# A change to a kernel

A Trainium2 kernel in Tile. Each change is traced through the code before it is run; then its result is given, and at the end why.

## The inputs

From the reference program:

~~~python
kernel_name = 'mk_gnn_resnorm_d2_gnn_r8_e5a633'
~~~

The reference program's inputs, by name, type and shape:

~~~text
x: float32 [6250, 256]
src: int32 [100000]
dst: int32 [100000]
L0_gnn_weight: float32 [512, 256]
L0_gnn_bias: float32 [256]
L1_gnn_W_gc: float32 [256, 256]
L1_gnn_b_gc: float32 [256]
L1_gnn_W_res: float32 [256, 256]
L1_gnn_b_res: float32 [256]
L1_gnn_Wg: float32 [256, 64]
L1_gnn_bg: float32 [64]
L1_gnn_w1: float32 [64, 256, 512]
L1_gnn_b1: float32 [64, 512]
L1_gnn_w2: float32 [64, 512, 256]
L1_gnn_b2: float32 [64, 256]
L1_gnn_gamma: float32 [256]
L1_gnn_beta: float32 [256]
~~~

## The kernel

This version passes the check below. Parts that the changes do not touch are left out, as marked.

~~~python
from contextlib import ExitStack
import concourse.bass as bass
import concourse.tile as tile
from concourse import mybir
from concourse.bass import ds
from concourse.masks import make_identity
from concourse._compat import with_exitstack
F32 = mybir.dt.float32
F16 = mybir.dt.float16
BF16 = mybir.dt.bfloat16
I32 = mybir.dt.int32
AF = mybir.ActivationFunctionType
OP = mybir.AluOpType
AX = mybir.AxisListType
PSUM = bass.MemoryType.PSUM
DRAM = bass.MemoryType.DRAM
P = 128
N = 6250
D = 256
E = 100000
H = 512
NEXP = 64
CAP = 1024
EPS = 1e-5
NT = (N + P - 1) // P
NCH = (E + P - 1) // P
ETAIL = E - (NCH - 1) * P
NPAD = NT * P
ACH, DCH = 200, 264
DENSE, EDGE, MORE = 448, 384, 368
ND = (EDGE + MORE + P - 1) // P
DWIN = 10
DMAXG = 8
NACC = NPAD + P
WROWS = 2 * P
NWIDE = NEXP + (2 * N - NEXP * (P + 1)) // WROWS
BPE = CAP // P
NBLK = NEXP * BPE
WSTATIC = 28
NSTATIC = 44
RB = 7
OHB = 4
RBUF = (4, 6)
SECOND = {"x1": 2, "pT": 1, "t2": 2, "pB": 1, "pC": 1}
DX = D + NEXP
LAYER = {"xw": 3, "xb": 3, "po": 2, "o": 5, "rv": 2, "h3": 2}
FIRST = 64
OUTSIDE = float(1 << 20)
def rows(t):
    return min(P, N - t * P)
def edge_groups(c0, c1, width, most):
    groups = []
    while c0 < c1:
# ... lines 54 to 63 left out
AGRP = edge_groups(0, ACH, DWIN, DMAXG)
DGRP = AGRP + edge_groups(ACH, DCH, DWIN, DMAXG)
FINE = 24
GGRP = edge_groups(DCH, NCH - FINE, P, 16) + edge_groups(NCH - FINE, NCH, P, 4)
AT_ONCE = max(i for i, (_, g) in enumerate(GGRP) if g >= 7)
# ... lines 69 to 81 left out
TLAST, GNEED = tile_groups()
NG = NCH - DCH
class Steps:
    def __init__(self):
        self.now, self.queue, self.n = 0, [], 0
    def after(self, steps, fn):
        self.n += 1
        self.queue.append((self.now + steps, self.n, fn))
    def advance(self):
        self.now += 1
        while True:
            due = sorted((q for q in self.queue if q[0] <= self.now), key=lambda q: q[:2])
            if not due:
                return
            self.queue.remove(due[0])
            due[0][2]()
    def drain(self):
        while self.queue:
            self.advance()
class Track:
    def __init__(self, items, begin, end):
        self.items, self.n, self.done, self.begin, self.end = iter(items), len(items), 0, begin, end
    def at(self, step):
        due = self.n if step >= self.end else self.n * max(0, step + 1 - self.begin) // (self.end - self.begin)
        while self.done < due:
            next(self.items)()
            self.done += 1
# ... lines 109 to 131 left out
):
    nc = tc.nc
    def inclusive_sums(pool, start, n, tag):
        cur, step = start, 1
        while step < n:
            nxt = pool.tile([P, n], F32, name=f"{tag}_{step}")
            nc.vector.tensor_copy(nxt[:, :step], cur[:, :step])
            nc.vector.tensor_add(nxt[:, step:], cur[:, step:], cur[:, : n - step])
            cur, step = nxt, 2 * step
        return cur
    def ceil_div_p(pool, res, v, shape, tag):
        i = pool.tile(shape, I32, name=f"{tag}_i")
        nc.vector.tensor_scalar(i, v, float(P - 1), None, op0=OP.add)
        nc.vector.tensor_single_scalar(i, i, 7, op=OP.arith_shift_right)
        nc.vector.tensor_copy(res, i)
    dram = ctx.enter_context(tc.tile_pool(name="dram", bufs=1, space=DRAM))
    const = ctx.enter_context(tc.tile_pool(name="const", bufs=1))
    x3_rows = dram.tile([NPAD, 3, D], BF16, name="x3_rows")
    xw_rows = dram.tile([NPAD, D], F32, name="xw_rows")
    h3_rows = dram.tile([NPAD, 2, 3, P], BF16, name="h3_rows")
    x1_rows = dram.tile([NPAD, D], F32, name="x1_rows")
    xx_tok = dram.tile([NPAD, D], F32, name="xx_tok")
    core = dram.tile([2 * NPAD, D], F32, name="core")
    ident = const.tile([P, P], F32, name="ident")
    make_identity(nc, ident)
    iota_p = const.tile([P, 1], F32, name="iota_p")
    nc.gpsimd.iota(iota_p, pattern=[[0, 1]], base=0, channel_multiplier=1,
                   allow_small_or_imprecise_dtypes=True)
    iota_row = const.tile([P, P], F32, name="iota_row")
    nc.gpsimd.iota(iota_row, pattern=[[1, P]], base=0, channel_multiplier=0,
                   allow_small_or_imprecise_dtypes=True)
    eps_col = const.tile([P, 1], F32, name="eps_col")
    nc.vector.memset(eps_col, EPS)
    ones = const.tile([P, P], F32, name="ones")
    nc.vector.memset(ones, 1.0)
    gpctx = ExitStack()
    gp = gpctx.enter_context(tc.tile_pool(name="gp", bufs=1, side="right"))
    acc = gp.tile([P, 2, NACC], F32, name="acc")
    deg = gp.tile([P, NT], F32, name="deg")
    hist = gp.tile([P, NT], F32, name="hist")
    rsq_in = gp.tile([P, NT], F32, name="rsq_in")
    keep = gpctx.enter_context(tc.tile_pool(name="keep", bufs=1, side="right"))
    sound = keep.tile([P, 1], F32, name="sound")
    doubt = keep.tile([P, 1], F32, name="doubt")
    with ExitStack() as gctx:
        ep = gctx.enter_context(tc.tile_pool(name="ep", bufs=1))
        src_i = ep.tile([P, NCH], I32, name="src_i")
        nc.sync.dma_start(src_i, src_t)
        adj_pool = gctx.enter_context(tc.tile_pool(name="adj_pool", bufs=1))
        adj_a = adj_pool.tile([P, NT, DENSE], BF16, name="adj_a")
        adj_b = adj_pool.tile([P, NT, MORE], BF16, name="adj_b")
        ep1ctx = ExitStack()
        ep1 = ep1ctx.enter_context(tc.tile_pool(name="ep1", bufs=1))
        iota_h = ep1.tile([P, DWIN * NT], F16, name="iota_h")
        iota_bf = ep.tile([P, P], BF16, name="iota_bf")
        iota_lo = ep.tile([P, P, OHB], BF16, name="iota_lo")
        iota_hi = ep1.tile([P, NT, OHB], BF16, name="iota_hi")
# ... lines 189 to 196 left out
        ones_bf = ep.tile([P, 1], BF16, name="ones_bf")
        nc.vector.memset(ones_bf, 1.0)
        bias0_b = ep1.tile([P, D], F32, name="bias0_b")
        nc.scalar.dma_start(bias0_b, bass.AP(tensor=L0_gnn_bias.tensor, offset=L0_gnn_bias.offset,
                                             ap=[[0, P], [1, D]]))
        w0 = ep1.tile([P, 4, D], F32, name="w0")
        nc.scalar.dma_start(w0, L0_gnn_weight.rearrange("(k p) n -> p k n", p=P))
        rel = ep.tile([P, NCH], F32, name="rel")
        ngp = (NG + OHB - 1) // OHB * OHB
        near = ep.tile([P, ngp], BF16, name="near")
        nlh = (NCH + OHB - 1) // OHB * OHB
        lo = ep1.tile([P, nlh], BF16, name="lo")
        hi = ep1.tile([P, nlh], BF16, name="hi")
        ng = len(DGRP) + len(GGRP)
        base_i = ep.tile([1, ng], I32, name="base_i")
        wlo = ep1.tile([P, ng], F32, name="wlo")
        whi = ep1.tile([P, ng], F32, name="whi")
        extra = ep.tile([1, 2], I32, name="extra")
        nothing = ep1.tile([P, 512], F32, name="nothing")
# ... lines 216 to 224 left out
        with tc.tile_pool(name="pl", bufs=1) as pl, tc.tile_pool(name="pps", bufs=1, space=PSUM) as pps:
            dst_i = pl.tile([P, NCH], I32, name="dst_i")
            nc.sync.dma_start(dst_i, dst_t)
            dst_f = pl.tile([P, NCH], F32, name="dst_f")
            need = pl.tile([P, len(GGRP)], F32, name="need")
# ... lines 230 to 236 left out
            upmost = pl.tile([P, P], F32, name="upmost")
            nc.vector.tensor_scalar(upmost, ones, iota_p, None, op0=OP.is_gt)
            nc.vector.tensor_copy(dst_f, dst_i)
            pfirst = pps.tile([P, 2, 512], F32, name="pfirst")
# ... lines 241 to 244 left out
            first = pl.tile([P, NCH], F32, name="first")
            nc.vector.tensor_copy(first.rearrange("p (k c) -> p k c", k=2), pfirst[:, :, :half])
            base = pl.tile([P, NCH], F32, name="base")
            late = pl.tile([P, DCH], F32, name="late")
# ... lines 249 to 255 left out
            gbase = pl.tile([P, ng], F32, name="gbase")
            of_gathered = [r for r in runs if r[0] >= len(DGRP)]
            of_counted = [r for r in runs if r[0] < len(DGRP)]
            def bases(some):
                for i, c0, col, g, n in some:
                    gv = first[:, c0 : c0 + n * g].rearrange("p (n g) -> p n g", g=g)
                    nc.vector.tensor_copy(base[:, col : col + n * g].rearrange("p (n g) -> p n g", g=g),
                                          gv[:, :, 0:1].to_broadcast([P, n, g]))
            def group_bases(some):
                for i, c0, col, g, n in some:
                    nc.vector.tensor_copy(gbase[:, i : i + n],
                                          base[:, col : col + n * g].rearrange("p (n g) -> p g n", g=g)[:, 0, :])
# ... lines 268 to 270 left out
            wdst = pl.tile([P, ng], I32, name="wdst")
            wtmp = pl.tile([P, ng], I32, name="wtmp")
# ... lines 273 to 283 left out
            bad = pl.tile([P, 4], F32, name="bad")
            least = pl.tile([P, len(DGRP)], F32, name="least")
# ... lines 286 to 295 left out
            out_w = pl.tile([P, NCH], F32, name="out_w")
# ... lines 297 to 299 left out
            real = pl.tile([P, 1], F32, name="real")
# ... lines 301 to 306 left out
            hi_i = pl.tile([P, NCH], I32, name="hi_i")
# ... lines 308 to 311 left out
            lo_i = pl.tile([P, NCH], I32, name="lo_i")
# ... lines 313 to 322 left out
        def gather_rows(r, table, index):
            nc.gpsimd.indirect_dma_start(out=r, out_offset=None, in_=table,
                                         in_offset=bass.IndirectOffsetOnAxis(ap=index, axis=0))
        def group_sums(steps, sums, pt, j, turned=None, lag=(3, 5)):
            def turn():
                for h in range(2):
                    nc.tensor.transpose(pt[:, h, :], sums[:, h * P : (h + 1) * P], ident)
                if turned is not None:
                    turned()
            def add():
                b = nc.vector.value_load(base_i[0:1, j : j + 1], min_val=0, max_val=N - 1)
                a = acc[:, :, ds(b, P)]
                nc.vector.tensor_add(a, a, pt)
            steps.after(lag[0], turn)
            steps.after(lag[1], add)
        def near4(pool, c0):
            oh = pool.tile([P, P, OHB], BF16, name="oh4")
            nc.vector.tensor_tensor(oh, iota_lo, near[:, None, c0 : c0 + OHB].to_broadcast([P, P, OHB]), op=OP.is_equal)
            return oh
        def dense_product(steps, psd, parts, side, windows):
            pd = {(h, w): psd.tile([P, b - a], F32, name=f"pd{h}{w}") for h in range(2) for w, (_, a, b, _) in enumerate(windows)}
            nxt = []
            def one(t, half):
                while half == 0 and len(nxt) < 3 and t + len(nxt) < NT:
                    nxt.append(parts(t + len(nxt)))
                x3 = nxt[0]
                for k in range(3 * half, 3 * half + 3):
                    s, h = divmod(k, 2)
                    for w, (adj, a, b, _) in enumerate(windows):
                        nc.tensor.matmul(pd[h, w], side(x3, s, h), adj[:, t, a:b], start=(t == 0 and s == 0),
                                         stop=(t == NT - 1 and s == 2))
                if half:
                    nxt.pop(0)
            def add():
                for (h, w), v in pd.items():
                    _, a, b, to = windows[w]
                    to = acc[:, h, to : to + b - a]
                    nc.vector.tensor_add(to, to, v)
            return [lambda t=t, k=k: one(t, k) for t in range(NT) for k in range(2)] + [lambda: steps.after(1, add)]
        def clear_sums():
            with tc.For_i(0, trips[1], 1) as t:
                one = ones[:, None, :].to_broadcast([P, 2, P])
                nc.vector.tensor_sub(acc[:, :, ds(t * P, P)], one, one)
        def any_order(table, counts):
            with ExitStack() as c:
                wk = c.enter_context(tc.tile_pool(name="wkx", bufs=2))
                ps = c.enter_context(tc.tile_pool(name="psx", bufs=2, space=PSUM))
                with tc.For_i(0, trips[0], 1) as ch:
                    si = wk.tile([P, 1], I32, name="si")
                    nc.vector.tensor_copy(si, src_i[:, ds(ch, 1)])
                    di = wk.tile([P, 1], I32, name="di")
                    nc.sync.dma_start(di, dst_t[:, ds(ch, 1)])
                    to = wk.tile([P, 1], F32, name="to")
                    nc.vector.tensor_copy(to, di)
                    if counts:
                        r = wk.tile([P, D], F32, name="r")
                        gather_rows(r, table, si[:, 0:1])
                    else:
                        r3 = wk.tile([P, 2, 3, P], BF16, name="r3")
                        gather_rows(r3.rearrange("p h s c -> p (h s c)"), table.rearrange("n h s c -> n (h s c)"),
                                    si[:, 0:1])
                        r = wk.tile([P, D], F32, name="r")
# ... lines 385 to 388 left out
                    for w0_ in range(0, NPAD, P):
                        tw = wk.tile([P, 1], F32, name="tw")
                        nc.vector.tensor_scalar(tw, to, float(-w0_), None, op0=OP.add)
                        oh = wk.tile([P, P], F32, name="ohx")
                        nc.vector.tensor_scalar(oh, iota_row, tw, None, op0=OP.is_equal)
                        px = ps.tile([P, 2, P], F32, name="px")
# ... lines 395 to 398 left out
                        if counts:
                            pc = ps.tile([P, NT], F32, name="pc")
# ... lines 401 to 406 left out
        def held(free, name):
            while not free[name]:
                yield 1
            free[name] -= 1
        def layer1(wk, ps, row, agg, rdeg, rsq_out, free, used=None, ready=None, begin=None):
            yield from held(free, "xw")
            xw = wk.tile([P, D], F32, name="xw", bufs=LAYER["xw"])
# ... lines 414 to 416 left out
            xb = wk.tile([P, D], F32, name="xb", bufs=LAYER["xb"])
# ... lines 418 to 424 left out
            po = ps.tile([P, D], F32, name="po1", bufs=LAYER["po"])
# ... lines 426 to 431 left out
            o = wk.tile([P, D], F32, name="o", bufs=LAYER["o"])
# ... lines 433 to 437 left out
            sm = wk.tile([P, 2], F32, name="sm", bufs=6)
            ss, sd = sm[:, 0:1], sm[:, 1:2]
            junk = wk.tile([P, D], F32, name="junk", bufs=2)
# ... lines 441 to 446 left out
            bn = wk.tile([P, 6], F32, name="bn", bufs=4)
            nc.vector.bn_stats(bn, o)
            mv = wk.tile([P, 2], F32, name="mv", bufs=4)
# ... lines 450 to 459 left out
            h3 = wk.tile([P, 2, 3, P], BF16, name="h3", bufs=LAYER["h3"])
# ... lines 461 to 465 left out
            rv = wk.tile([P, 2, P], F32, name="rv", bufs=LAYER["rv"])
            nc.vector.scalar_tensor_tensor(rv, ov, rsq_out, part[0], op0=OP.mult, op1=OP.subtract)
            free["o"] += 1
            yield 1
            nc.scalar.copy(part[1], rv)
            yield 1
            nc.vector.tensor_sub(part[2], rv, part[1])
# ... lines 473 to 476 left out
        def staged(steps, gen):
            def go():
                wait = next(gen, None)
                if wait is not None:
                    steps.after(wait, go)
            go()
        with ExitStack() as c:
            wk = c.enter_context(tc.tile_pool(name="wkg", bufs=2))
            ps1 = c.enter_context(tc.tile_pool(name="ps1", bufs=1, space=PSUM))
            ps2 = c.enter_context(tc.tile_pool(name="ps2", bufs=2, space=PSUM))
# ... lines 487 to 491 left out
            rsq_out = wk.tile([P, NT], F32, name="rsq_out", bufs=1)
            rdegs = wk.tile([P, NT], F32, name="rdegs", bufs=1)
# ... lines 494 to 497 left out
            def edge_rows(pool, ch, dt):
                oh = pool.tile([P, P], dt, name="oh")
                r = rel[:, ch : ch + 1]
                if dt == F32 and ch % 2 and ch - DCH > 12:
                    nc.vector.tensor_scalar(oh, iota_row, r, None, op0=OP.is_equal)
                else:
                    nc.scalar.activation(oh, iota_row, AF.Abs, bias=r, scale=-1.0)
                    nc.scalar.activation(oh, oh, AF.Relu, bias=ones[:, 0:1], scale=-1.0)
                return oh
            def group_end(g_, po):
                j = len(DGRP) + g_
                lag = (1, 1, 3, 5, 5, 6) if g_ < AT_ONCE else (0,) * 6
                sums = wk.tile([P, D + 1], F32, name="sums")
                pt = ps1.tile([P, 3, P], F32, name="pt")
                def turned():
                    ohw = wk.tile([P, P], F32, name="ohw", bufs=2)
                    nc.vector.tensor_scalar(ohw, iota_row, wlo[:, j : j + 1], None, op0=OP.is_equal)
                    ohn = wk.tile([P, NT], F32, name="ohn", bufs=2)
                    nc.vector.tensor_scalar(ohn, iota_row[:, :NT], whi[:, j : j + 1], sums[:, D:],
                                            op0=OP.is_equal, op1=OP.mult)
                    def count():
                        nc.tensor.matmul(pt[:, 2, :NT], ohw, ohn, start=True, stop=True)
                    if lag[0]:
                        steps.after(lag[0], count)
                    else:
                        count()
                steps.after(lag[1], lambda: nc.scalar.copy(sums, po))
                group_sums(steps, sums, pt[:, :2, :], j, turned, lag[2:4])
                steps.after(lag[4], lambda: nc.vector.tensor_add(deg, deg, pt[:, 2, :NT]))
                steps.after(lag[5], lambda: complete.__setitem__(0, g_))
            def gathered():
                ahead = 4
                ready = []
                def more_rows(ch):
                    if ch >= NCH:
                        return
                    i = ch - DCH
                    if ch < xch:
                        ready.append(edge_rows(ohf, ch, F32))
                    else:
                        if i % OHB == 0 or near_now[0] is None:
                            near_now[0] = near4(ohp, i - i % OHB)
                        ready.append(near_now[0][:, :, i % OHB])
                near_now = [None]
                with tc.tile_pool(name="stf", bufs=1, side="right") as stf, \
                        tc.tile_pool(name="ohf", bufs=6, side="right") as ohf:
                    bufs_f = [stf.tile([P, D + 1], F32, name=f"rows{i}") for i in range(7)]
# ... lines 545 to 548 left out
                    for g_, (c0, g) in enumerate(GGRP[:xgrp]):
                        po = ps2.tile([P, D + 1], F32, name="po")
# ... lines 551 to 561 left out
                for g_, (c0, g) in enumerate(GGRP):
                    if g_ < xgrp:
                        continue
                    po = ps2.tile([P, D + 1], F32, name="po")
# ... lines 566 to 577 left out
            def three(wx, t0):
                n = min(2, NT - t0)
                nodes = slice(t0 * P, (t0 + n) * P)
                xt = wx.tile([P, 2, D], F32, name="xt")
                x3 = wx.tile([P, 2, 3, D], BF16, name="x3")
                v = xt[:, :n, :]
                nc.sync.dma_start(v, x[nodes, :].rearrange("(t p) c -> p t c", p=P))
                yield 4
                nc.scalar.copy(x3[:, :n, 0, :], v)
                yield 1
                nc.vector.tensor_sub(v, v, x3[:, :n, 0, :])
                yield 1
                nc.scalar.copy(x3[:, :n, 1, :], v)
                yield 1
                nc.vector.tensor_sub(x3[:, :n, 2, :], v, x3[:, :n, 1, :])
                yield 1
                nc.sync.dma_start(x3_rows[nodes].rearrange("(t p) s c -> p t s c", p=P), x3[:, :n])
            def own(wx, psx, t):
                row = slice(t * P, (t + 1) * P)
                tt = wx.tile([P, 2, P], F32, name="tt")
                nc.sync.dma_start(tt, xtv[:, :, row])
                yield 4
                po = psx.tile([P, D], F32, name="px")
# ... lines 601 to 603 left out
                xw = wx.tile([P, D], F32, name="xwo")
                nc.scalar.copy(xw, po)
                yield 2
                nc.sync.dma_start(xw_rows[row, :], xw)
            def low_rows(ohc, c0):
                ohl = ohc.tile([P, P, OHB], BF16, name="ohl")
                nc.vector.tensor_tensor(ohl, iota_lo, lo[:, None, c0 : c0 + OHB].to_broadcast([P, P, OHB]),
                                        op=OP.is_equal)
                return ohl
            def high_rows(pool, c0):
                ohh = pool.tile([P, NT, OHB], BF16, name="ohh")
                nc.vector.tensor_tensor(ohh, iota_hi, hi[:, None, c0 : c0 + OHB].to_broadcast([P, NT, OHB]),
                                        op=OP.is_equal)
                return ohh
            ph, n_by_source = [None], [0]
            def by_source(low, high):
                nc.tensor.matmul(ph[0], low, high, start=(n_by_source[0] == 0), stop=(n_by_source[0] == NCH - 1))
                n_by_source[0] += 1
            def counts(ohc, psa):
# ... lines 623 to 626 left out
                lows, places, pa = {}, {}, [None]
                def prepare(ch):
                    if ch >= DCH:
                        return
                    if ch % OHB == 0:
                        lows[ch] = low_rows(ohc, ch), high_rows(ohc, ch)
                    oha = ohc.tile([P, NT * DWIN], BF16, name="oha", bufs=4)
                    nc.vector.tensor_scalar(oha, iota_h, rel[:, ch : ch + 1], None, op0=OP.is_equal)
                    places[ch] = oha
                def add(j, pa):
                    adj, most = (adj_a, DENSE - DWIN) if j < len(AGRP) else (adj_b, MORE - DWIN)
                    b = nc.vector.value_load(base_i[0:1, j : j + 1], min_val=0, max_val=most)
                    a = adj[:, :, ds(b, 1)]
                    nc.vector.tensor_add(a, a, pa[:, :, 0:1])
                    b = nc.scalar.value_load(base_i[0:1, j : j + 1], min_val=0, max_val=most)
                    nc.scalar.copy(adj[:, :, ds(b + 1, DWIN - 1)], pa[:, :, 1:])
                def one(ch):
                    for k in range(0, 3) if ch == 0 else (2,):
                        prepare(ch + k)
                    j, first, last = where[ch]
                    if first:
                        pa[0] = psa[0].tile([P, NT, DWIN], F32, name="pa")
                    low, high = (v[:, :, ch % OHB] for v in lows[ch - ch % OHB])
                    nc.tensor.matmul(pa[0].rearrange("p t w -> p (t w)"), low, places.pop(ch), start=first, stop=last)
                    by_source(low, high)
                    if last:
                        steps.after(2, lambda pa=pa[0]: add(j, pa))
                return [lambda ch=ch: one(ch) for ch in range(DCH)]
            def sources():
                made = {}
                def prepare(c0):
                    if c0 < NCH:
                        ohh = high_rows(ohp, c0)
                        ohs = ohp.tile([P, P, OHB], BF16, name="ohs")
                        nc.vector.tensor_tensor(ohs, iota_lo, lo[:, None, c0 : c0 + OHB].to_broadcast([P, P, OHB]),
                                                op=OP.is_equal)
                        made[c0] = ohs, ohh
                def one(c0):
                    for k in (0, 1) if c0 == DCH else (1,):
                        prepare(c0 + k * OHB)
                    ohs, ohh = made.pop(c0)
                    for k in range(min(OHB, NCH - c0)):
                        by_source(ohs[:, :, k], ohh[:, :, k])
                return [lambda c0=c0: one(c0) for c0 in range(DCH, NCH, OHB)]
            def by_destination(psg):
                pieces = [(adj_a, d, min(P, DENSE - d), d // P) for d in range(0, DENSE, P)]
                pieces += [(adj_b, d - EDGE, min(P, EDGE + MORE - d), d // P) for d in range(EDGE, EDGE + MORE, P)]
                pg = psg.tile([P, len(pieces)], F32, name="pg")
                def some(w, t0, t1):
                    adj, a, n, _ = pieces[w]
                    for t in range(t0, t1):
                        nc.tensor.matmul(pg[:n, w : w + 1], adj[:, t, a : a + n], ones_bf,
                                         start=(t == 0), stop=(t == NT - 1))
                def add():
                    for w, (_, _, n, t) in enumerate(pieces):
                        a = deg[:n, t : t + 1]
                        nc.vector.tensor_add(a, a, pg[:n, w : w + 1])
                return [lambda w=w, t0=t0: some(w, t0, min(t0 + 7, NT)) for w in range(len(pieces))
                        for t0 in range(0, NT, 7)] + [lambda: steps.after(2, add)]
            def out_degrees(ph, psf):
                nc.vector.tensor_copy(hist, ph)
                over = wk.tile([P, 2], F32, name="over", bufs=1)
# ... lines 689 to 691 left out
                pf = psf.tile([P, 1], F32, name="pf")
# ... lines 693 to 700 left out
            def first_layer(t, wl, psl):
# ... lines 702 to 705 left out
                def begin():
                    passed[0] += 1
                    nc.vector.tensor_scalar_max(rdeg, deg[:, t : t + 1], 1.0)
                    nc.vector.reciprocal(rdeg, rdeg)
                staged(steps, layer1(wl, psl, row, lambda k: acc[:, k, row], rdeg, rsq_out[:, t : t + 1], free,
                                     lambda: nc.scalar.copy(acc[:, :, row],
                                                            nothing[:, : 2 * P].rearrange("p (h c) -> p h c", h=2)),
                                     lambda: TLAST[t] <= complete[0] and passed[0] == turn, begin))
            passed = [0, 0]
            X_END, A_END, END = 44, 262, 320
            DA_END, DB_END, B_GAP = 386, 476, 3.8
            with tc.manual_schedule(engines=ordered), ExitStack() as c1:
                cx, ca, cb, hold, cd, cg = (ExitStack() for _ in range(6))
                wx3 = cx.enter_context(tc.tile_pool(name="wx3", bufs=7))
# ... lines 720 to 728 left out
                def dense(end, adj, n, to):
                    psd = cd.enter_context(tc.tile_pool(name="psd", bufs=1, space=PSUM, side="right"))
                    xd = cd.enter_context(tc.tile_pool(name="xd", bufs=4, side="right"))
                    def parts(t):
                        x3 = xd.tile([P, 3, D], BF16, name="x3d")
                        nc.sync.dma_start(x3, x3_rows[t * P : (t + 1) * P])
                        return x3
                    return Track(dense_product(steps, psd, parts, lambda x3, s, h: x3[:, s, h * P : (h + 1) * P],
                                               [(adj, 0, n, to)]), steps.now + 1, end)
                def work(i):
                    nonlocal due, wl, psl, ohp, dense_done
                    if i == X_END + 9:
                        cx.close()
                        st = c1.enter_context(tc.tile_pool(name="st", bufs=1))
                        for k in range(nbuf):
                            bufs.append(st.tile([P, 3 * D + 1], BF16, name=f"rows3{k}"))
                            nc.vector.memset(bufs[k][:, 3 * D :], 1.0)
                        ohp = c1.enter_context(tc.tile_pool(name="ohp", bufs=3))
                        psh = hold.enter_context(tc.tile_pool(name="psh", bufs=1, space=PSUM))
                        ph[0] = psh.tile([P, NT], F32, name="ph")
                        ohc = hold.enter_context(tc.tile_pool(name="ohc", bufs=3))
                        psx = ca.enter_context(tc.tile_pool(name="psx1", bufs=1, space=PSUM))
                        psa[0] = ca.enter_context(tc.tile_pool(name="psa", bufs=3, space=PSUM))
                        wx = ca.enter_context(tc.tile_pool(name="wx", bufs=3))
# ... lines 753 to 758 left out
                    if i == A_END:
                        ca.close()
                        psa[0] = cb.enter_context(tc.tile_pool(name="psb", bufs=2, space=PSUM))
                        tracks.append(dense(DA_END, adj_a, DENSE, 0))
                    if i == END:
                        cb.close()
                        with tc.tile_pool(name="psf", bufs=1, space=PSUM) as psf:
                            out_degrees(ph[0], psf)
                        hold.close()
                        wl = c1.enter_context(tc.tile_pool(name="wl", bufs=2))
                        psl = c1.enter_context(tc.tile_pool(name="psl", bufs=1, space=PSUM))
                        psg = cg.enter_context(tc.tile_pool(name="psg", bufs=1, space=PSUM))
# ... lines 771 to 790 left out
                while True:
                    work(i)
                    if i == END + 40:
                        for k, n in enumerate((NCH, NT)):
                            trips.append(nc.values_load(extra[0:1, k : k + 1], min_val=0, max_val=n))
                    if i < NG - 1:
                        next(rows_of_g)
# ... lines 798 to 809 left out
        with ExitStack() as c:
            wk = c.enter_context(tc.tile_pool(name="wkr", bufs=1))
            ps = c.enter_context(tc.tile_pool(name="psr", bufs=1, space=PSUM))
            with tc.For_i(0, trips[1], 1) as t:
                agg = wk.tile([P, 2, P], F32, name="agg")
                nc.vector.tensor_copy(agg, acc[:, :, ds(t * P, P)])
                a = acc[:, :, ds(t * P, P)]
                nc.vector.tensor_sub(a, agg, agg)
                rdeg = wk.tile([P, 2], F32, name="rdeg")
                nc.vector.tensor_copy(rdeg[:, 0:1], deg[:, ds(t, 1)])
                nc.vector.tensor_copy(rdeg[:, 1:2], hist[:, ds(t, 1)])
                nc.vector.tensor_scalar_max(rdeg, rdeg, 1.0)
                nc.scalar.activation(rdeg[:, 1:2], rdeg[:, 1:2], AF.Sqrt)
                nc.vector.reciprocal(rdeg, rdeg)
                for _ in layer1(wk, ps, ds(t * P, P), lambda k: agg[:, k, :], rdeg[:, 0:1], rdeg[:, 1:2], dict(LAYER)):
                    pass
        ep1ctx.close()
        rt = gctx.enter_context(tc.tile_pool(name="rt", bufs=1))
        keep2 = gpctx.enter_context(tc.tile_pool(name="keep2", bufs=1, side="right"))
        top = keep2.tile([P, 2, NT], F32, name="top")
        sofar = keep2.tile([P, NEXP], BF16, name="sofar")
        nc.vector.memset(sofar, 0.0)
        table = keep2.tile([P, 2, NBLK], F32, name="table")
        zero = rt.tile([P, D], F32, name="zero")
        nc.vector.memset(zero, 0.0)
        wg = rt.tile([P, 2, NEXP], F32, name="wg")
        nc.scalar.dma_start(wg, L1_gnn_Wg.rearrange("(k p) n -> p k n", p=P))
        wide = []
        for n, w in (("wres", L1_gnn_W_res), ("wgc", L1_gnn_W_gc)):
            wt = rt.tile([P, 2, DX], F32, name=n)
# ... lines 840 to 842 left out
        bcol = rt.tile([P, 2, 2], F32, name="bcol")
        for i, v in enumerate((L1_gnn_b_gc, L1_gnn_b_res)):
            nc.scalar.dma_start(bcol[:, i, :], v.rearrange("(k p) -> p k", p=P))
        bias3 = rt.tile([3, DX], BF16, name="bias3")
        def widen(wk, ps):
            for w in wide:
                for k in range(2):
                    pn = ps.tile([P, 2, P], F32, name="pT")
# ... lines 851 to 853 left out
                    wt = wk.tile([P, 2, P], F32, name="t2", bufs=SECOND["t2"])
                    nc.scalar.copy(wt, pn)
                    yield 1
                    pc = ps.tile([P, NEXP], F32, name="pC")
                    for h in range(2):
                        nc.tensor.matmul(pc, wt[:, h, :], wg[:, h, :], start=(h == 0), stop=(h == 1))
                    yield 1
                    nc.scalar.copy(w[:, k, D:], pc)
            nc.vector.tensor_add(bcol[:, 0, :], bcol[:, 0, :], bcol[:, 1, :])
            brow = [wk.tile([P, DX], F32, name="xl")[:1, :] for _ in range(2)]
# ... lines 864 to 868 left out
            pc = ps.tile([P, NEXP], F32, name="pC")
# ... lines 870 to 875 left out
            parts = wk.tile([P, 2, NBLK], BF16, name="blk", bufs=3).rearrange("p s n -> p (s n)")[:1, :]
# ... lines 877 to 883 left out
        enum = rt.tile([P, NEXP], F32, name="enum")
        nc.vector.tensor_scalar(enum, iota_row[:, :NEXP], float(-NEXP), None, op0=OP.add)
        upper = rt.tile([P, P], BF16, name="upper")
        nc.vector.tensor_scalar(upper, iota_row, iota_p, None, op0=OP.is_gt)
        full_bf = rt.tile([P, P], BF16, name="full_bf")
        nc.vector.memset(full_bf, 1.0)
        iota_b = rt.tile([P, NBLK], F16, name="iota_b")
        nc.gpsimd.iota(iota_b, pattern=[[1, NBLK]], base=1, channel_multiplier=0,
                       allow_small_or_imprecise_dtypes=True)
        tile_no = rt.tile([P, NT], F32, name="tile_no")
        nc.gpsimd.iota(tile_no, pattern=[[1, NT]], base=0, channel_multiplier=0,
                       allow_small_or_imprecise_dtypes=True)
        live = rt.tile([P, NT], F32, name="live")
        nc.vector.memset(live, 1.0)
        nc.vector.tensor_scalar(live[:, NT - 1 :], iota_p, float(rows(NT - 1)), None, op0=OP.is_lt)
        twice = rt.tile([P, 2], F32, name="twice")
        for s in range(2):
            nc.vector.tensor_scalar(twice[:, s : s + 1], iota_p, 2.0, float(s + 1), op0=OP.mult, op1=OP.add)
        def mixed(*lists):
            lists = [list(v) for v in lists]
            while any(lists):
                for v in lists:
                    if v:
                        v.pop(0)()
        def layer2(wk, ps, pq, row, agg, rsq, top_t, last, number, free, waiting, to_table, ready=None):
            vec = nc.vector
            yield from held(free, "x1")
            x1 = wk.tile([P, D], F32, name="x1", bufs=SECOND["x1"])
# ... lines 912 to 914 left out
            pn = ps.tile([P, 2, P], F32, name="pT")
# ... lines 916 to 920 left out
            t2 = wk.tile([P, 2, P], F32, name="t2", bufs=SECOND["t2"])
# ... lines 922 to 925 left out
            pr = pq.tile([P, DX], F32, name="pR")
# ... lines 927 to 931 left out
            pg = pq.tile([P, DX], F32, name="pG")
# ... lines 933 to 936 left out
            xl = wk.tile([P, DX], F32, name="xl")
# ... lines 938 to 940 left out
            sel = wk.tile([P, 2, NEXP], BF16, name="sel", bufs=3)
            at = wk.tile([P, 2], F32, name="at", bufs=3)
            tmp = wk.tile([P, NEXP], F32, name="tmp")
            both = wk.tile([P, NEXP], BF16, name="both")
            place = wk.tile([P, 2], F32, name="place", bufs=3)
# ... lines 946 to 959 left out
            if last is not None:
                first.append(lambda: vec.tensor_scalar(place, place, last, None, op0=OP.mult))
            mixed(first, *([waiting.pop(0)] if waiting else []))
            free["pB"] += 1
            nc.sync.dma_start(xx_tok[row, :], xl[:, :D])
            yield 5
            yield from held(free, "pC")
            pc = ps.tile([P, NEXP], F32, name="pC")
# ... lines 968 to 970 left out
            rank = wk.tile([P, 2, NEXP], F32, name="rank")
            slot = wk.tile([P, 2], F32, name="slot")
            pi = wk.tile([P, 2], I32, name="pi")
            ij = wk.tile([P, 2, 2], I32, name="ij")
            fj = wk.tile([P, 2, 2], F32, name="fj")
            blk = wk.tile([P, 2, NBLK], BF16, name="blk", bufs=3)
            rw = wk.tile([P, 2, P], BF16, name="rw", bufs=3)
# ... lines 978 to 999 left out
            rs = wk.tile([P, 2, 2, P], BF16, name="rs", bufs=3)
# ... lines 1001 to 1005 left out
        with ExitStack() as c:
            st = c.enter_context(tc.tile_pool(name="st2", bufs=1))
            ohg = c.enter_context(tc.tile_pool(name="ohg2", bufs=4))
            wk = c.enter_context(tc.tile_pool(name="wkg2", bufs=2))
            ps1 = c.enter_context(tc.tile_pool(name="ps3", bufs=1, space=PSUM))
            both_po = ps1.tile([P, 2, 2, P], F32, name="both_po")
            nbuf, ng2 = 12, NCH - DCH
            bufs = [st.tile([P, 2, 3, P], BF16, name=f"rows3{i}") for i in range(nbuf)]
# ... lines 1014 to 1016 left out
            def gathered3():
                ready = [near4(ohg, 0), near4(ohg, OHB)]
                for g_, (c0, g) in enumerate(GGRP):
                    po = both_po[:, g_ % 2, :, :]
                    for ch in range(c0, c0 + g):
# ... lines 1022 to 1032 left out
                        if ch == c0 + g - 1:
                            sums = wk.tile([P, D], F32, name="sums")
                            lag = (1, 3, 5, 6) if g_ < AT_ONCE else (0, 0, 0, 0)
                            steps.after(lag[0], lambda po=po, sums=sums: nc.scalar.copy(sums, po.rearrange("p h c -> p (h c)")))
                            pt = ps1.tile([P, 2, P], F32, name="pt")
# ... lines 1038 to 1040 left out
            def parts3(t):
                x3 = wk.tile([P, 2, 3, P], BF16, name="x3", bufs=5)
                nc.sync.dma_start(x3, h3_rows[t * P : (t + 1) * P])
                return x3
            D2_END = 116
            T_GAP = (ng2 - D2_END - 12) / NT
            with tc.manual_schedule(engines=ordered), ExitStack() as c2:
                cd = ExitStack()
                psd = cd.enter_context(tc.tile_pool(name="psd2", bufs=1, space=PSUM))
# ... lines 1050 to 1053 left out
                def to_table(pairs):
                    for rw, blk in pairs:
                        for i in range(2):
                            nc.tensor.matmul(pw[i], rw[:, i, :], blk, start=not made, stop=(len(made) == 2 * NT - 1))
                        made.append(rw)
                rows_of_g = gathered3()
                i, t, due = 0, 0, 0.0
                while i < ng2 or len(made) < 2 * NT or steps.queue:
# ... lines 1062 to 1064 left out
                    if i == D2_END + 3:
                        cd.close()
                        psq = c2.enter_context(tc.tile_pool(name="psq", bufs=1, space=PSUM))
                        psw = c2.enter_context(tc.tile_pool(name="psw", bufs=1, space=PSUM))
                        pw += [psw.tile([P, NBLK], F32, name=f"pw{k}") for k in range(2)]
# ... lines 1070 to 1092 left out
        with ExitStack() as c:
            wk = c.enter_context(tc.tile_pool(name="wkr2", bufs=1))
            ps = c.enter_context(tc.tile_pool(name="psr2", bufs=1, space=PSUM))
            with tc.For_i(0, trips[1], 1) as t:
                agg = wk.tile([P, 2, P], F32, name="agg")
                nc.vector.tensor_copy(agg, acc[:, :, ds(t * P, P)])
                col = wk.tile([P, 4], F32, name="col")
                for k, v in enumerate((rsq_in, live, tile_no)):
                    nc.vector.tensor_copy(col[:, k : k + 1], v[:, ds(t, 1)])
                best = wk.tile([P, 2], F32, name="best")
                def add_table(pairs):
                    pw = [ps.tile([P, NBLK], F32, name=f"pw{i}") for i in range(2)]
                    for s, (rw, blk) in enumerate(pairs):
                        for i in range(2):
                            nc.tensor.matmul(pw[i], rw[:, i, :], blk, start=(s == 0), stop=(s == 1))
                    for i in range(2):
                        nc.vector.tensor_add(table[:, i, :], table[:, i, :], pw[i])
# ... lines 1110 to 1114 left out
    route = ctx.enter_context(tc.tile_pool(name="route", bufs=1))
    gate1 = route.tile([P, NT], F32, name="gate1")
    gate2 = route.tile([P, NT], F32, name="gate2")
    take = route.tile([P, NBLK + 2], I32, name="take")
    give = route.tile([P, NBLK + 2], I32, name="give")
    unit_exp = route.tile([1, 2, P], I32, name="unit_exp")
    unit_blk = route.tile([1, 2, P], I32, name="unit_blk")
    b1c = route.tile([P, 2, 4, P], F32, name="b1c")
    more = route.tile([1, 2], I32, name="more")
    with ExitStack() as c:
        rp = c.enter_context(tc.tile_pool(name="rp", bufs=1))
        wk = c.enter_context(tc.tile_pool(name="wkr", bufs=3))
        ps = c.enter_context(tc.tile_pool(name="psr", bufs=1, space=PSUM))
        b1s = rp.tile([NEXP, H], F32, name="b1s")
        nc.sync.dma_start(b1s, L1_gnn_b1)
        ex = rp.tile([P, NT], F32, name="ex")
# ... lines 1131 to 1135 left out
        every = rp.tile([P, P], BF16, name="every")
        nc.vector.memset(every, 1.0)
        ptot = ps.tile([P, NEXP], F32, name="ptot")
        nc.tensor.matmul(ptot, every, sofar, start=True, stop=True)
        kept = rp.tile([P, NEXP], F32, name="kept")
        nc.vector.tensor_scalar_min(kept, ptot, float(CAP))
        nblk = rp.tile([P, NEXP], F32, name="nblk")
        ceil_div_p(rp, nblk, kept, [P, NEXP], "nblk")
        units = rp.tile([P, 2, NEXP], F32, name="units")
        half = rp.tile([P, NEXP], I32, name="half")
# ... lines 1146 to 1150 left out
        place = rp.tile([P, 2, NEXP], F32, name="place")
# ... lines 1152 to 1160 left out
        which = rp.tile([P, NBLK], F32, name="which")
# ... lines 1162 to 1167 left out
        none = rp.tile([P, NBLK], F32, name="none")
# ... lines 1169 to 1171 left out
        for k in range(2):
            le = wk.tile([P, NEXP], F32, name="le")
            nc.vector.tensor_scalar(le, upto[k], iota_p, None, op0=OP.is_le)
            eb = wk.tile([P, 1], F32, name="eb")
            nc.vector.tensor_reduce(eb, le, AX.X, OP.add)
            beyond = wk.tile([P, 1], F32, name="beyond")
            nc.vector.tensor_scalar(beyond, eb, float(NEXP), None, op0=OP.is_ge)
            nc.vector.tensor_scalar_min(eb, eb, float(NEXP - 1))
            pe = ps.tile([P, 3, P], F32, name="pe")
# ... lines 1181 to 1183 left out
            ub = wk.tile([P, NEXP], F32, name="ub")
            nc.vector.tensor_mul(ub, le, place[:, k, :])
            fb = wk.tile([P, 1], F32, name="fb")
# ... lines 1187 to 1194 left out
            ebt = wk.tile([NEXP, P], F32, name="ebt")
            nc.vector.tensor_copy(ebt, pe[:NEXP, 1, :])
            pb1 = ps.tile([P, 4, P], F32, name="pb")
# ... lines 1198 to 1201 left out
    xx_pool = ctx.enter_context(tc.tile_pool(name="xx_pool", bufs=1))
    xx_all = xx_pool.tile([P, NT, D], F32, name="xx_all")
    x1_all = xx_pool.tile([P, NT, D], F32, name="x1_all")
    beta_b = xx_pool.tile([P, D], F32, name="beta_b")
    gamma_b = xx_pool.tile([P, D], F32, name="gamma_b")
# ... lines 1207 to 1213 left out
    def fetch(wp, e):
        w1t = wp.tile([P, 2 * H], F32, name="w1t")
        nc.sync.dma_start(w1t, w1v[ds(e, 1)].rearrange("o p f -> (o p) f"))
        w2t = wp.tile([P, 4 * D], F32, name="w2t")
        nc.sync.dma_start(w2t, w2v[ds(e, 1)].rearrange("o p f -> (o p) f"))
        b2b = wp.tile([P, D], F32, name="b2b")
        nc.sync.dma_start(b2b, L1_gnn_b2[ds(e, 1), :].to_broadcast([P, D]))
        return w1t, w2t, b2b
    def rows_of(k, wk, b):
        nh = 2 - k
        ix = wk.tile([P, 2, nh], I32, name=f"ix{k}", bufs=RBUF[k])
        nc.gpsimd.tensor_copy(ix[:, 0, :], take[:, ds(b, nh)])
        nc.gpsimd.tensor_copy(ix[:, 1, :], give[:, ds(b, nh)])
        xb = wk.tile([P, nh, D], F32, name=f"xb{k}", bufs=RBUF[k])
        for h in range(nh):
            nc.gpsimd.indirect_dma_start(out=xb[:, h, :], out_offset=None, in_=xx_tok,
                                         in_offset=bass.IndirectOffsetOnAxis(ap=ix[:, 0, h : h + 1], axis=0))
        return ix, xb
    def unit(k, wk, ps, w1t, w2t, b2b, ix, xb, bias):
        nh = 2 - k
        pt = ps.tile([P, 2, 2, P], F32, name="pt")
# ... lines 1235 to 1238 left out
        xt = wk.tile([P, 2, nh, P], F32, name=f"xt{k}")
        nc.vector.tensor_copy(xt, pt[:, :, :nh, :])
        ph = ps.tile([P, 4, 2, P], F32, name="ph")
        h1 = wk.tile([P, 4, nh, P], F32, name=f"h1{k}")
# ... lines 1243 to 1248 left out
        else:
# ... lines 1250 to 1253 left out
            hr = wk.tile([P, H], F32, name="hr")
# ... lines 1255 to 1263 left out
        ob = wk.tile([P, nh, D], F32, name=f"ob{k}")
        for h in range(nh):
            po = ps.tile([P, D], F32, name="po")
# ... lines 1267 to 1275 left out
    with ExitStack() as c:
        wp = c.enter_context(tc.tile_pool(name="wp", bufs=4))
        gk = c.enter_context(tc.tile_pool(name="gkm", bufs=1))
        wk = c.enter_context(tc.tile_pool(name="wkm", bufs=3))
        ps = c.enter_context(tc.tile_pool(name="psm", bufs=2, space=PSUM))
# ... lines 1281 to 1308 left out
        for k, done in enumerate((WSTATIC, NSTATIC)):
            gives.clear()
            with tc.For_i(0, n_more[k], 1) as i:
                e = nc.sync.value_load(unit_exp[0:1, k, ds(i + done, 1)], min_val=0, max_val=NEXP - 1)
                b = nc.gpsimd.value_load(unit_blk[0:1, k, ds(i + done, 1)], min_val=0, max_val=NBLK)
                bu = wk.tile([P, 4], F32, name="bu")
                nc.vector.tensor_copy(bu, b1c[:, k, :, ds(i + done, 1)].rearrange("p c o -> p (c o)"))
                unit(k, wk, ps, *fetch(wp, e), *rows_of(k, gk, b), lambda hc: bu[:, hc : hc + 1])
    with ExitStack() as c:
        fp = c.enter_context(tc.tile_pool(name="fp", bufs=1))
        wk = c.enter_context(tc.tile_pool(name="wkf", bufs=6))
        ones_bf = fp.tile([P, P], BF16, name="ones_bf")
        nc.vector.memset(ones_bf, 1.0)
        picks = fp.tile([P, 3], F32, name="picks")
        for i in range(3):
            nc.vector.tensor_scalar(picks[:, i : i + 1], iota_p, float(i), None, op0=OP.is_equal)
        def three_rows(v, name):
            rest = fp.tile([P, D], F32, name=f"{name}_rest")
            part = fp.tile([P, 3, D], BF16, name=f"{name}_part")
            res = fp.tile([P, D], BF16, name=name)
            nc.vector.tensor_copy(part[:, 0, :], v)
            nc.vector.tensor_sub(rest, v, part[:, 0, :])
            nc.vector.tensor_copy(part[:, 1, :], rest)
            nc.vector.tensor_sub(part[:, 2, :], rest, part[:, 1, :])
            nc.vector.tensor_scalar(res, part[:, 0, :], picks[:, 0:1], None, op0=OP.mult)
            for i in (1, 2):
                nc.vector.scalar_tensor_tensor(res, part[:, i, :], picks[:, i : i + 1], res, op0=OP.mult, op1=OP.add)
            return res
        gain = fp.tile([P, D], F32, name="gain")
        mean = fp.tile([P, D], F32, name="mean")
        shift = fp.tile([P, D], F32, name="shift")
        ordered = {mybir.EngineType.PE, mybir.EngineType.DVE, mybir.EngineType.Activation, mybir.EngineType.SP}
        with tc.manual_schedule(engines=ordered):
            with tc.tile_pool(name="pacc", bufs=1, space=PSUM) as pacc, tc.tile_pool(name="pd", bufs=3, space=PSUM) as pd:
                centre = fp.tile([P, D], F32, name="centre")
                total = pacc.tile([P, D], F32, name="total")
                spread = pacc.tile([P, D], F32, name="spread")
                squares = []
                def add_squares():
                    t, n, sq = squares.pop(0)
                    nc.tensor.matmul(spread, ones[:n], sq[:n], start=(t == 0), stop=(t == NT - 1))
                for t in range(NT):
                    n = rows(t)
                    ys = wk.tile([P, 2, D], F32, name="ys")
# ... lines 1353 to 1357 left out
                    if t == 0:
                        pc = pd.tile([P, D], F32, name="d")
# ... lines 1360 to 1362 left out
                    sq = wk.tile([P, D], F32, name="sq")
                    if t % 2:
                        d = pd.tile([P, D], F32, name="d")
# ... lines 1366 to 1378 left out
                off = fp.tile([P, D], F32, name="off")
# ... lines 1380 to 1386 left out
            with tc.tile_pool(name="pz", bufs=8, space=PSUM) as pz:
                pairs = [(t, min(t + 2, NT)) for t in range(0, NT, 2)]
                zs, mvs = {}, {}
                def span(p):
                    a, b = pairs[p]
                    return rows(b - 1), b - a, slice(a, b)
                def residual(p):
                    n, w, ts = span(p)
                    zs[p] = pz.tile([P, 2, D], F32, name="z")
                    nc.tensor.matmul(zs[p][:n, :w, :], ident[:n, :n], x1_all[:n, ts, :], start=True, stop=False)
                def scaled(p):
                    n, w, ts = span(p)
                    nc.vector.tensor_mul(xx_all[:n, ts, :], xx_all[:n, ts, :],
                                         gain[:n, None, :].to_broadcast([n, w, D]))
                    nc.tensor.matmul(zs[p][:n, :w, :], ident[:n, :n], xx_all[:n, ts, :], start=False, stop=False)
                def shifted(p):
                    n, w, ts = span(p)
                    nc.tensor.matmul(zs[p][:n, :w, :], ones_bf[:, :n], shift3[:, None, :].to_broadcast([P, w, D]),
                                     start=False, stop=True)
                def statistics(p):
                    n, w, ts = span(p)
                    mvs[p] = wk.tile([P, 2, 2], F32, name="mv")
                    for i in range(w):
                        bn = wk.tile([P, 6], F32, name="bn")
                        nc.vector.bn_stats(bn[:n], zs[p][:n, i, :])
                        nc.vector.bn_aggr(mvs[p][:n, i, :], bn[:n])
                def root(p):
                    n, w, ts = span(p)
                    sd = wk.tile([P, 2, 2], F32, name="sd")
                    nc.scalar.activation(sd[:n, 0, :w], mvs[p][:n, :w, 1], AF.Sqrt, bias=eps_col[:n])
                    return sd
                def finish(p, sd):
                    n, w, ts = span(p)
                    nc.vector.reciprocal(sd[:n, 0, :w], sd[:n, 0, :w])
                    nc.vector.scalar_tensor_tensor(sd[:n, 1, :w], mvs[p][:n, :w, 0], -1.0, sd[:n, 0, :w],
                                                   op0=OP.mult, op1=OP.mult)
                    o = wk.tile([P, 2, D], F32, name="o")
                    for i in range(w):
                        nc.scalar.activation(o[:n, i, :], zs[p][:n, i, :], AF.Identity, bias=sd[:n, 1, i : i + 1],
                                             scale=sd[:n, 0, i : i + 1])
                    a = pairs[p][0] * P
                    nc.sync.dma_start(out[a : a + (w - 1) * P + n, :].rearrange("(t p) d -> p t d", p=n), o[:n, :w, :])
# ... lines 1429 to 1448 left out
_INS = ["L0_gnn_weight", "L0_gnn_bias", "L1_gnn_W_gc", "L1_gnn_b_gc", "L1_gnn_W_res", "L1_gnn_b_res", "L1_gnn_Wg",
        "L1_gnn_bg", "L1_gnn_w1", "L1_gnn_b1", "L1_gnn_w2", "L1_gnn_b2", "L1_gnn_gamma", "L1_gnn_beta"]
_OUTS = [((N, D), "float32")]
def kernel(**inputs):
# ... lines 1453 to 1465 left out
    for name, v in laid:
        a = _np.ascontiguousarray(v)
        arrays[f"in_{name}_dram"] = a
        args.append(nc.dram_tensor(f"in_{name}_dram", a.shape, _mybir.dt.from_np(a.dtype), kind="ExternalInput").ap())
    for i, (shape, dtype) in enumerate(_OUTS):
        dt = _mybir.dt.from_np(_np.dtype(dtype))
        args.append(nc.dram_tensor(f"out_{i}_dram", shape, dt, kind="ExternalOutput").ap())
# ... lines 1473 to 1478 left out
~~~

## The check

Each version is built for the chip and then run in the instruction-level simulator with its race detector on. The run must end, and the outputs must be finite and agree with the reference within bounds. A version can fail by a data race, a semaphore race, a deadlock, NaN or inf, wrong values, a read of memory that it has not written, or a refusal by the build. The simulator fills memory that was never written with NaN and refuses most reads of bytes that still belong to an earlier tile. Tile gives a tile its slot at its first write; tiles of one tag take their slots in the order in which the code first writes them, while other ready work may be reordered; a deadlock over slots is found when the kernel is built.

## Change 1, to the kernel above

~~~diff
--- before.py
+++ after.py
@@ -624,7 +624,7 @@
                 for j, (c0, g) in enumerate(DGRP):
                     for ch in range(c0, c0 + g):
                         where[ch] = (j, ch == c0, ch == c0 + g - 1)
-                lows, places, pa = {}, {}, [None]
+                lows, places, pa, firsts = {}, {}, [None], []
                 def prepare(ch):
                     if ch >= DCH:
                         return
@@ -637,9 +637,11 @@
                     adj, most = (adj_a, DENSE - DWIN) if j < len(AGRP) else (adj_b, MORE - DWIN)
                     b = nc.vector.value_load(base_i[0:1, j : j + 1], min_val=0, max_val=most)
                     a = adj[:, :, ds(b, 1)]
-                    nc.vector.tensor_add(a, a, pa[:, :, 0:1])
+                    firsts.append(nc.vector.tensor_add(a, a, pa[:, :, 0:1]))
                     b = nc.scalar.value_load(base_i[0:1, j : j + 1], min_val=0, max_val=most)
-                    nc.scalar.copy(adj[:, :, ds(b + 1, DWIN - 1)], pa[:, :, 1:])
+                    others = nc.scalar.copy(adj[:, :, ds(b + 1, DWIN - 1)], pa[:, :, 1:])
+                    for v in firsts:
+                        tc.declare_no_dep(others.ins, v.ins, reason="a first column lies in front of all columns stored later")
                 def one(ch):
                     for k in range(0, 3) if ch == 0 else (2,):
                         prepare(ch + k)
~~~

### Trace

1. The diff, in order.
 - `firsts` is a new Python list made once per `counts` call. It holds instructions and allocates nothing.
 - In `add(j, pa)` the return of `nc.vector.tensor_add(a, a, pa[:, :, 0:1])` is appended. The instruction and its operands are unchanged.
 - The return of `nc.scalar.copy(...)` is kept as `others`. For every `v` in `firsts`, the pair (`others`, `v`) is declared free of dependency. The pair touches `adj_a` or `adj_b` in SBUF and the PSUM tile `pa`.
 - No tag, shape, slot or index changes, so space cannot move.

2. Which pairs are released? At j=0 the append comes before the loop, so the list is [v0] and the pair is (o0, v0). At j=1 the pairs are (o1, v0) and (o1, v1). At a middle j=20 there are 21 pairs, (o20, v20) included. At the last j there are `len(DGRP)` pairs, its own again included. No pair (v_{j+1}, o_j) is ever declared.

3. Do the columns in `adj` meet? v_j reads and writes column b_j. o_j writes b_j+1 to b_j+9. With b_0=0 that is column 0 against 1..9. If b_1=7, v1 uses column 7, v0 used column 0 and o1 writes 8..16. In general v_i with i ≤ j sits at b_i ≤ b_j, as long as group bases rise within one half. That holds for destinations in ascending order; the exact base computation is partly left out. Across the halves, `adj_a` and `adj_b` are different tiles. At the cap, b=438 in `adj_a` gives columns 439..447, inside 448; b=358 in `adj_b` gives 359..367, inside 368. The stated reason holds for SBUF bytes.

4. Is the real overlap still ordered? In the example v1 adds to column 7, which o0 stored. That pair is (v1, o0), with v1 traced later, and it is not in the declarations. Its RAW wait of Vector on Scalar remains. o0 against o1 are both ScalarE writes, in a strict FIFO queue, and their dependency is not declared away either. Running o1 before v1 changes no value, since their columns differ.

5. Are readers and the initial zeros affected? `dense_product` and `by_destination` read `adj` on TensorE, and their dependencies on v and o instructions are untouched. The initial clearing of `adj` is on lines left out. The declarations name only pairs made of an `others` and a first-column add, so a direct edge to a clear is not named. Whether the tracker would have carried that edge only through v0 cannot be settled from printed code.

6. Is `adj` the only memory shared by o_j and v_j? No. v_j reads `pa[:, :, 0:1]` and o_j reads `pa[:, :, 1:]`. The tile is `psa[0].tile([P, NT, DWIN], F32)`: NT = (6250+127)//128 = 49, so 49*10*4 = 1960 bytes per partition, within one 2048-byte bank. Both reads cover all 128 partitions, hence all four quadrants of that bank. The columns are disjoint but the bank is the same.

7. Does that matter when both only read? The Trainium skill's PSUM page says that VectorE and ScalarE reading one bank × quadrant together raises `PSUM_COLLISION`, even for disjoint columns. Colliding readers mostly get wrong data. An edge between the two engines is therefore needed, and the edge from o_j to v_j was the one supplying it.

8. Does another wait keep them apart? Both need the last matmul of group j, which releases both at once. v_j also waits for o_{j-1}, and o_j follows o_{j-1} on ScalarE, so that too frees both together. Each `value_load` runs on its own engine and reads `base_i`; neither waits for the other. The manual schedule fixes order per engine, not across engines. The release of the `pa` slot waits for both readers but comes after them. Nothing printed orders v_j against o_j.

9. How likely is an overlap in time? v_j handles 49 elements per partition and o_j handles 49*9 = 441. Both start shortly after the same matmul, for every group in `DGRP`. The unordered pair exists on every trip. For older v_i with i < j, `pa` is another tile and two live tiles never share a bank; v_i and o_j conflict there only through `adj`, with separate columns.

10. Are the reads otherwise legal? Operands are as before, and no unwritten byte becomes reachable. No wait cycle can arise, since edges are only removed. Slots are still released after both accessors.

11. Weighing: the SBUF argument behind the declaration is sound for rising bases, so values in `adj` would stand. The pair (o_j, v_j) also shares a PSUM bank, which the reason does not cover, and its only order is gone. The forecast is a data race, a bank conflict on `pa`, met at the first group. The remaining doubt is whether the declaration also drops the bank edge and whether two reads of one bank are reported.

Verdict before the run: it fails with a data race (chance of passing: 30 in 100).

### Result

The version failed with a data race.

~~~text
PsumBankConflict: PSUM bank conflict (core 0): Activation READ(pa_1081) and the earlier DVE READ(pa_1081) both use PSUM bank 5, partitions 0-31, and nothing orders them: the earlier instruction is DVE instruction #256 and engine Activation is only synchronized with DVE instructions through #246.
Prior Instruction I-1192 : DVE TensorTensor wait:S[PE_49]>=88 out=[dt.bfloat16@adj_a_99_set:R[DVE_tmp_41090][[21952, 128], [448, 49]]] in=[dt.bfloat16@adj_a_99_set:R[DVE_tmp_41090][[21952, 128], [448, 49]], dt.float32@pa_1081_set:[[490, 128], [10, 49]]] op=AluOpType.add 
Current Instruction I-1202 : ACT TensorCopy wait:S[PE_49]>=88 out=[dt.bfloat16@adj_a_99_set:R[Activation_tmp_41086][[21952, 128], [448, 49], [1, 9]]] in=[dt.float32@pa_1081_set+1:[[490, 128], [10, 49], [1, 9]]]  update:S[Activation_49]++1
~~~

## Why change 1 failed

Another version passed the same check. Against the failing version:

~~~diff
--- before.py
+++ after.py
@@ -635,13 +635,13 @@
                     places[ch] = oha
                 def add(j, pa):
                     adj, most = (adj_a, DENSE - DWIN) if j < len(AGRP) else (adj_b, MORE - DWIN)
-                    b = nc.vector.value_load(base_i[0:1, j : j + 1], min_val=0, max_val=most)
-                    a = adj[:, :, ds(b, 1)]
-                    firsts.append(nc.vector.tensor_add(a, a, pa[:, :, 0:1]))
                     b = nc.scalar.value_load(base_i[0:1, j : j + 1], min_val=0, max_val=most)
                     others = nc.scalar.copy(adj[:, :, ds(b + 1, DWIN - 1)], pa[:, :, 1:])
                     for v in firsts:
                         tc.declare_no_dep(others.ins, v.ins, reason="a first column lies in front of all columns stored later")
+                    b = nc.vector.value_load(base_i[0:1, j : j + 1], min_val=0, max_val=most)
+                    a = adj[:, :, ds(b, 1)]
+                    firsts.append(nc.vector.tensor_add(a, a, pa[:, :, 0:1]))
                 def one(ch):
                     for k in range(0, 3) if ch == 0 else (2,):
                         prepare(ch + k)
~~~

The loop runs after `firsts.append(nc.vector.tensor_add(a, a, pa[:, :, 0:1]))`, so `declare_no_dep(others.ins, v.ins, ...)` also names the current group's own add. That pair shares more than `adj`: the add reads column 0 of `pa`, and the copy reads `pa[:, :, 1:]`. `pa` takes 49*10*4 = 1960 bytes, one 2048-byte bank. Both instructions wait only for `S[PE_49]>=88`. Activation is synchronized with DVE only through #246, while the add is #256, so both may read bank 5 together.

The deciding rule is in the message and in the Trainium skill's PSUM page: two engines may not access one bank × quadrant at once, reads included. In the original kernel the undeclared dependency of the copy on the add protected these same reads.

The repair traces the copy and its declarations before the vector lines. `firsts` then holds only earlier groups' adds, which read other `pa` tiles. The current add is traced after the copy and is never declared free of that copy, only of later groups' copies, so its bank dependency on its own group's copy stays. That is a cure. The columns of `adj` stay apart as long as bases rise within a half.

A chip would be harmed: that page measured overlapping ScalarE and VectorE reads raising `PSUM_COLLISION` on 20 of 20 executes, mostly with wrong data. This kernel on a chip: not run.

The trace in hindsight. The forecast was right. Step 2 found that the pair (o_j, v_j) is declared, and steps 6 to 8 decided it: a shared bank, a rule that covers two reads, and no other wait. The result settles both closing doubts: the declaration drops the bank edge too, and two reads of one bank are reported. It also bears out step 8, since both instructions show the same PE wait. The message does not say which group `pa_1081` is, so "met at the first group" in step 11 stays unconfirmed. Steps 3 and 5 leaned on left-out lines for the rising bases and the clearing, and said so.

To carry over. When a declared independence between two engines' instructions is argued from one buffer's columns, list every operand the pair shares; disjoint columns of one PSUM tile within one bank × quadrant still need an order, even for two reads. Check also whether the list already holds the current trip's own instruction.
